# A change to a kernel

A Trainium2 kernel in raw Bass for eight cores. Each change is traced through the code before it is run; then its result is given, and at the end why.

## The inputs

From the reference program:

~~~python
kernel_name = 'mk_seq_preln_d1_jaxref_2048_a7bc33'
def setup_inputs(seed: int = 0):
    np.random.seed(seed)
    _w = jnp.asarray
    def _L0_attn_setup():
        import jax, jax.numpy as jnp
        import numpy as np
        import math
        B, T, D = (2, 2048, 2048)
        H, G, DQ, DV = (16, 4, 128, 128)
        REP = H // G
        ROPE_THETA = 10000.0
        def _rope(x):
            t = x.shape[2]
            inv_freq = 1.0 / ROPE_THETA ** (jnp.arange(0, DQ, 2, dtype=jnp.float32) / DQ)
            freqs = jnp.arange(t, dtype=jnp.float32)[:, None] * inv_freq[None, :]
            freqs = jnp.repeat(freqs, 2, axis=-1)
            cos, sin = (jnp.cos(freqs), jnp.sin(freqs))
            x2 = x.reshape(*x.shape[:-1], DQ // 2, 2)
            rot = jnp.stack([-x2[..., 1], x2[..., 0]], axis=-1).reshape(x.shape)
            return x * cos + rot * sin
        def _alibi(t):
            slopes = 2.0 ** (-jnp.arange(1, H + 1, dtype=jnp.float32) * 8.0 / H)
            pos = jnp.arange(t, dtype=jnp.float32)
            diff = jnp.abs(pos[:, None] - pos[None, :])
            return -diff[None, :, :] * slopes[:, None, None]
        key = jax.random.key(seed)
        ks = jax.random.split(key, 5)
        s = 0.02
        return {'hidden_states': jax.random.normal(ks[0], (B, T, D), jnp.float32), 'Wq': jax.random.normal(ks[1], (D, H * DQ), jnp.float32) * s, 'Wk': jax.random.normal(ks[2], (D, G * DQ), jnp.float32) * s, 'Wv': jax.random.normal(ks[3], (D, G * DV), jnp.float32) * s, 'Wo': jax.random.normal(ks[4], (H * DV, D), jnp.float32) * s, 'bo': jnp.zeros((D,), jnp.float32)}
    _L0_attn_in = _L0_attn_setup()
    def _L0_ffn_setup():
        import jax, jax.numpy as jnp
        import numpy as np
        GROUP_SIZE = 64
        def ternary_quant(w_fp32, g=GROUP_SIZE):
            w = w_fp32.astype(jnp.bfloat16)
            w_g = w.reshape(-1, g)
            scale = jnp.clip(jnp.mean(jnp.abs(w_g), axis=-1, keepdims=True), 1e-08, None)
            q = jnp.clip(jnp.round(w_g / scale), -1, 1)
            w_hat = (q * scale).reshape(w.shape)
            return w + jax.lax.stop_gradient(w_hat - w)
        def rms_norm(x):
            eps = jnp.finfo(x.dtype).eps.astype(jnp.float32)
            xf = x.astype(jnp.float32)
            inv = jax.lax.rsqrt(jnp.mean(xf * xf, axis=-1, keepdims=True) + eps)
            return (xf * inv).astype(x.dtype)
        key = jax.random.key(seed)
        k1, k2, k3 = jax.random.split(key, 3)
        B, S, D = (2, 2048, 2048)
        H = 4 * D
        x = jax.random.normal(k1, (B, S, D), dtype=jnp.float32).astype(jnp.bfloat16)
        w_gate_up = jax.random.normal(k2, (2 * H, D), dtype=jnp.float32) * 0.02
        w_proj = jax.random.normal(k3, (D, H), dtype=jnp.float32) * 0.02
        return {'x': x, 'w_gate_up': w_gate_up, 'w_proj': w_proj}
    _L0_ffn_in = _L0_ffn_setup()
    _d = {
        "L0_attn_hidden_states": _L0_attn_in["hidden_states"],
        "L0_attn_Wq": _L0_attn_in["Wq"],
        "L0_attn_Wk": _L0_attn_in["Wk"],
        "L0_attn_Wv": _L0_attn_in["Wv"],
        "L0_attn_Wo": _L0_attn_in["Wo"],
        "L0_attn_bo": _L0_attn_in["bo"],
        "L0_ffn_w_gate_up": _L0_ffn_in["w_gate_up"],
        "L0_ffn_w_proj": _L0_ffn_in["w_proj"],
    }
    _x0 = _d["L0_attn_hidden_states"]
    _d["L0_attn_hidden_states"] = jax.random.normal(jax.random.fold_in(jax.random.key(seed), 1), (2, 4096, 2048), dtype=_x0.dtype)
    del _x0
    return _d
~~~

## The kernel

This version passes the check below. Parts that the changes do not touch are left out, as marked.

~~~python
import numpy as np
import ml_dtypes
from contextlib import ExitStack
import concourse.bass as bass
import concourse.mybir as mybir
F32 = mybir.dt.float32
BF16 = mybir.dt.bfloat16
AF = mybir.ActivationFunctionType
ALU = mybir.AluOpType
AX = mybir.AxisListType
BF = ml_dtypes.bfloat16
SOFTCAP = 30.0
ROPE_THETA = 10000.0
LN_EPS = 1e-5
RMS_EPS = float(np.finfo(np.float32).eps)
SCALE_MIN = float(np.float32(BF(1e-8)))
T, D, H, G, HFF = 4096, 2048, 16, 4, 8192
DC = D // 128
NT, NCH = T // 128, T // 512
ORDER = (2, 0, 3, 4, 1, 5, 6, 7)
NSTEP = 144
NSLOT = 8
OWN = 128 * NSLOT
GW = G * 128
REP = H // G
# ... lines 26 to 28 left out
NBLK = NB1 + DC * 4
BASE = 16512
KB = 1024
CS = 1.0 / (SOFTCAP * float(np.sqrt(128.0)))
SLOPES = [float(np.float32(2.0) ** np.float32(-(h + 1) * 8.0 / H)) for h in range(H)]
def tiles_of(lane):
    return [lane + 4 * k for k in range(8)] + [t for t in range(NT) if t % 4 != lane]
def quad(b):
    return (b, 8 + 3 * b, 9 + 3 * b, 10 + 3 * b)
def wo_dc(n):
    return n if n < DC else 2 * DC - 1 - n
def wo_slot(n):
    return n % 6 if n < DC else (wo_slot(2 * DC - 1 - n) if n < DC + 6 else wo_slot(n - 6))
def wo_loaded(n):
    return n < DC or n >= DC + 6
def wo_count(n):
    return sum(1 for k in range(n + 1) if wo_loaded(k) and wo_slot(k) == wo_slot(n))
GROUPS = ([(blk, tc) for tc in range(2) for blk in range(4)]
          + [(blk, tc) for blk in range(4, NB1) for tc in range(2)])
def done(blk):
    if blk < 4:
        return 5 + blk
    return 2 * blk + 2 if blk < NB1 else 2 * NB1 + blk - NB1 + 1
def gate_count(blk, tc):
    return blk + 1 + tc if blk >= 4 else 2 * tc + blk // 2 + 1
def up_count(blk, tc):
    return blk + tc if blk >= 5 else 2 * tc + blk // 2 + 1
def chunk_items(ci, kinds):
    return [(kind, ci, i) for kind in kinds for i in range(4)]
ITEMS = (chunk_items(0, "TK") + chunk_items(1, "TK") + chunk_items(0, "V") + chunk_items(1, "V")
# ... lines 59 to 61 left out
NPRE = 28
NFRONT = 4
SHARE = [4, 4, 4, 12]
# ... lines 65 to 67 left out
STEPS = [(k, g, b) for k in range(NSLOT) for g in range(G) for b in range(k + 1)]
def place(item):
    return ITEMS.index(item)
def ended(item):
    return sum(1 for it in ITEMS[:place(item) + 1] if it[0] != "T")
def roped(item):
    return sum(1 for it in ITEMS[:place(item)] if it[0] in "KQ")
def valued(item):
    return sum(1 for it in ITEMS[:place(item)] if it[0] == "V")
def queried(item):
    return sum(1 for it in ITEMS[:place(item)] if it[0] == "Q")
def first_bank(item):
    return sum(2 if it[0] == "T" else 1 for it in ITEMS[:place(item)])
BANK_USE = [(it, j) for it in ITEMS for j in range(2 if it[0] == "T" else 1)]
def step_items(n):
    first = NPRE + sum(SHARE[:n])
    return ITEMS[first:first + SHARE[n]]
def diagonals(w):
    return sum(1 for v in range(w + 1) if STEPS[v // 2][0] == STEPS[v // 2][2])
def half_items(w):
    items = step_items(w // 2)
    cut = (len(items) + 1) // 2
    return items[cut:] if w % 2 else items[:cut]
def last_rotation(ci):
    return ("Q", ci, H - 1) if ci in (1, 4) else ("K", ci, 3)
def bf16_parts(v):
    v = np.asarray(v, dtype=np.float32)
    hi = v.astype(BF)
    r = v - hi.astype(np.float32)
    mid = r.astype(BF)
    return [hi, mid, (r - mid.astype(np.float32)).astype(BF)]
def x_slot(n):
    return n % 4 if n < 8 else n % 2
def x_count(n):
    return sum(1 for m in range(n + 1) if x_slot(m) == x_slot(n))
def x_before(n):
    return max([m for m in range(n) if x_slot(m) == x_slot(n)], default=-1)
def host_inputs(ins):
# ... lines 106 to 111 left out
    wvt = np.ascontiguousarray(wv.transpose(1, 0, 2)).reshape(128, DC * GW)
    wq = np.asarray(ins["Wq"], dtype=np.float32).reshape(DC, 128, H, 128)[:, :, :, split]
    wqt = np.ascontiguousarray(wq.transpose(2, 1, 0, 3)).reshape(H * 128, DC * 128)
    bo_fm = np.ascontiguousarray(np.asarray(ins["bo"], dtype=np.float32).reshape(128, DC))
    wo = np.asarray(ins["Wo"], dtype=np.float32).reshape(H, 128, 128, DC)
    wot = np.ascontiguousarray(wo.transpose(3, 1, 0, 2)).reshape(DC * 128, H * 128)
    w1 = np.asarray(ins["w_gate_up"], dtype=np.float32).reshape(2, 4, 128, 16, 128, 16)
    w1t = w1.transpose(1, 3, 0, 4, 5, 2).reshape(NB1 * 128, D)
    w2 = np.asarray(ins["w_proj"], dtype=np.float32).reshape(128, DC, 4, 128, 16)
    w2t = w2.transpose(1, 2, 3, 4, 0).reshape(DC * 4 * 128, 2048)
    wt = np.concatenate([w1t, w2t], axis=0)
    p = np.arange(128, dtype=np.int64)
    slope = np.array(SLOPES, dtype=np.float32)
    biasq = np.zeros((4, 32, H, 128), dtype=BF)
    for r, part in enumerate(bf16_parts(slope)):
        biasq[:, r], biasq[:, 3 + r] = part[:, None], part[:, None]
    for r, part in enumerate(bf16_parts(-slope[:, None] * p[None, :].astype(np.float32))):
        biasq[:, 6 + r] = part
    biasq = biasq.reshape(128, H * 128)
    in_maps = []
    for c in range(8):
        b, lane = c // 4, c % 4
        tiles = np.array(tiles_of(lane))
        order = (tiles[:, None] * 128 + p[None, :]).reshape(-1)
        qall = order[:OWN]
        xs = x[b][order, :]
        ang = order.astype(np.float64)[None, :] * inv[:, None]
        cos_fm = np.concatenate([np.cos(ang), np.cos(ang)]).astype(np.float32)
        sin_fm = np.concatenate([np.sin(ang), -np.sin(ang)]).astype(np.float32)
        near = np.array([tiles[t] - tiles[0] for t in quad(0)])
        dist = (128 * near[None, :, None] + p[:, None, None] - p[None, None, :]).reshape(128, 512)
        biask = np.zeros((4, 32, 8, 128), dtype=BF)
        biask[:, 0:3] = (128 * near[:, None] - 512 * np.arange(8)[None, :]).astype(BF)[:, None, :, None]
        biask[:, 3:6] = p.astype(BF)
        biask[:, 6:9] = 1.0
        biask = biask.reshape(128, 1024)
        in_maps.append(dict(
            x_all=xs, wq=wqt, wk=wkt, wv=wvt,
            wo=wot, bo_fm=bo_fm, wt=wt,
            cos_fm=cos_fm, sin_fm=sin_fm,
            ident=np.eye(128, dtype=BF), ones_sq=np.ones((128, 128), dtype=BF),
            blk4=np.kron(np.eye(32, dtype=np.float32), np.ones((4, 4), dtype=np.float32)).astype(BF),
            x_ofm=np.ascontiguousarray(
                xs[:OWN, :].T.reshape(128, DC, OWN).transpose(1, 0, 2)).reshape(D, OWN),
            biask=biask, biasq=biasq, causal=(dist <= 0).astype(BF),
        ))
    return in_maps
def assemble(results):
    out = np.empty((2, T, D), dtype=np.float32)
    for c in range(8):
        b, lane = c // 4, c % 4
        qall = (np.array(tiles_of(lane)[:NSLOT])[:, None] * 128 + np.arange(128)[None, :]).reshape(-1)
        out[b, qall, :] = results[c]["out_fm"].reshape(DC, 128, OWN).transpose(2, 1, 0).reshape(OWN, D)
    return out
SEMS = ("const wk0 wk1 wk2 wk3 wv atab tab xt0 xt1 xt2 xt3 wq0 wq1 wq2 bns bna half vareps rstd lnout ltp levac proj rope vevac "
        "qk tanh expo mask pv cevac dcopy recip ctx "
        "wo0 wo1 wo2 wo3 wo4 wo5 xin0 xin1 xin2 xin3 womm wores x1copy x1sq x1stat s2small s2rs ln2 x1store "
        "raw0 raw1 raw2 raw3 wpart wtot wsc wabs wsgn wmask wmul wq grp gate up sq sqmm "
        "r2small r2ln r2rs x1ld0 x1ld1 oscale oadd out0 out1").split()
class Prog:
    pass
def build():
    nc = bass.Bass("TRN2", target_bir_lowering=False)
    P = Prog()
    P.nc = nc
    top = ExitStack()
    EI, EO = "ExternalInput", "ExternalOutput"
    ap = {}
    for n_, sh, dt_, kd in [
        ("x_all", [T, D], F32, EI),
        ("wq", [H * 128, DC * 128], F32, EI), ("wk", [G * 128, D], F32, EI),
        ("wv", [128, DC * GW], F32, EI), ("wo", [H * 128, D], F32, EI),
        ("bo_fm", [128, DC], F32, EI),
        ("wt", [NBLK * 128, 2048], F32, EI), ("x_ofm", [D, OWN], F32, EI),
        ("cos_fm", [128, T], F32, EI), ("sin_fm", [128, T], F32, EI),
        ("ident", [128, 128], BF16, EI), ("ones_sq", [128, 128], BF16, EI), ("blk4", [128, 128], BF16, EI),
        ("biask", [128, 1024], BF16, EI), ("biasq", [128, H * 128], BF16, EI), ("causal", [128, 512], BF16, EI),
        ("out_fm", [D, OWN], F32, EO),
        ("x1s", [D, OWN], F32, "Internal"),
    ]:
        ap[n_] = nc.dram_tensor(n_, sh, dt_, kind=kd).ap()
    P.ap = ap
    P.s = {s: top.enter_context(nc.semaphore(s)) for s in SEMS}
    P.pq = top.enter_context(nc.psum_tensor("pq4", [128, 2048], F32))
    P.p4 = top.enter_context(nc.psum_tensor("pf4t", [128, 512], F32))
    P.p5 = top.enter_context(nc.psum_tensor("pf5t", [128, 512], F32))
    P.p6 = top.enter_context(nc.psum_tensor("pf6t", [128, 512], F32))
    P.p7 = top.enter_context(nc.psum_tensor("pf7t", [128, 512], F32))
    b = {}
    P.b = b
    def at(off, name, shape, dtype):
        b[name] = nc.alloc_sbuf_tensor_at(name, shape, dtype, offset=BASE + off)
        size = shape[1] * (4 if dtype == F32 else 2)
        end = off + (size + 31) // 32 * 32
        assert BASE + end <= 229344, name
        return end
# ... lines 208 to 228 left out
    o = at(o, "rt2", [128, 512], F32)
    for n_ in ("cos", "sin"):
        o = at(o, n_, [128, 512], F32)
    o = at(o, "biasq_sb", [128, H * 128], BF16)
    assert o <= 169 * KB
# ... lines 234 to 247 left out
    for i in range(6):
        o = at(o, f"wob{i}", [128, H * 128], BF16)
    for n_ in ("smm", "smv", "smr", "tmpw0"):
        o = at(o, n_, [128, 512], F32)
    o = at(o, "x1", [128, DC * OWN], F32)
    assert o <= 169 * KB
    o = 201 * KB
    for i in (0, 1):
        o = at(o, f"x1b{i}", [128, 512], BF16)
        o = at(o, f"x1q{i}", [128, 512], BF16)
    o = at(o, "tmpw1", [128, 512], F32)
    o = 2 * KB
    for i in (0, 1):
        o = at(o, f"wpart{i}", [128, 128], F32)
    for i in range(4):
        o = at(o, f"wsc{i}", [128, 128], BF16)
        o = at(o, f"wth{i}", [128, 128], BF16)
    for i in (0, 1):
        o = at(o, f"sq{i}", [128, OWN], BF16)
    o = at(o, "ln2x", [128, DC * OWN], BF16)
    for i in range(4):
        o = at(o, f"raw{i}", [128, 2048], BF16)
    for i in range(4):
        o = at(o, f"aw{i}", [128, 2048], BF16)
    o = at(o, "hn", [128, NH2 * OWN], BF16)
    o = at(9 * KB, "rbc", [128, OWN], F32)
    for i in (0, 1):
        o = at(o, f"x1l{i}", [128, OWN], F32)
        o = at(o, f"obuf{i}", [128, 512], F32)
    block = top.enter_context(nc.Block())
    block.tensor(lambda e: pe_program(e, P))
    block.scalar(lambda e: act_program(e, P))
    block.vector(lambda e: dve_program(e, P))
    block.gpsimd(lambda e: pool_program(e, P))
    block.sync(lambda e: sp_program(e, P))
    top.close()
    return nc
def pf(P, i, tw=512):
    if i < 4:
        return P.pq[:, i * 512: i * 512 + tw]
    return (P.p4, P.p5, P.p6, P.p7)[i - 4][:, 0:tw]
def own(P, name, dc, tc):
    return P.b[name][:, dc * OWN + tc * 512: dc * OWN + tc * 512 + 512]
def key_tile(P, g, st):
    o = (st // 4) * 2048 + g * 512 + (st % 4) * 128
    return P.b["kfm"][:, o:o + 128]
def value_tile(P, st):
    o = (7 - st // 4) * 2048 + (st % 4) * 512
    return P.b["vtm"][:, o:o + 512]
def q_cols(P, k, g):
    o = k * 2048 + g * 512
    return P.b["qctx"][:, o:o + 512]
def ctx_half(P, hc, tc):
    return P.b["qctx"][:, tc * 8192:(tc + 1) * 8192].rearrange("p (k f) -> p k f", f=2048)[:, :, hc * 128:hc * 128 + 128]
def lnfm(P, ci):
    return P.b["lnfm1" if ci == 0 else "lnfm0"]
def probs(P, w, i):
    return P.b[f"pr{w % 4}"][:, i * 512:(i + 1) * 512]
def chunk(P, k, c):
    return P.b[f"aw{k % 4}"][:, c * 128:(c + 1) * 128]
def sum_bank(P, k):
    return pf(P, (6 if k < 4 else 4) + k % 2)
def pe_program(e, P):
    s, b, pq = P.s, P.b, P.pq
    ident, ones = b["ident_sb"], b["ones_sq_sb"]
    e.wait_ge(s["const"], 64)
    def wait_bank(u):
        if u >= 2:
            (kind, ci, i), j = BANK_USE[u - 2]
            if kind == "T":
                e.wait_ge(s["levac"], 2 * (4 * ci + i) + j + 1)
            elif kind == "V":
                e.wait_ge(s["vevac"], valued((kind, ci, i)) + 1)
            else:
                e.wait_ge(s["rope"], 4 * roped((kind, ci, i)) + 3)
    def project(item):
# ... lines 324 to 337 left out
        bank = pf(P, 6 + u % 2)
        wait_bank(u)
        if kind == "Q":
            n = queried(item)
            e.wait_ge(s[f"wq{n % 3}"], 16 * (n // 3 + 1))
            for dc in range(DC):
                m = e.matmul(bank, b[f"wqh{n % 3}"][:, dc * 128:(dc + 1) * 128], ln[:, dc * 512:(dc + 1) * 512],
# ... lines 345 to 360 left out
    def scores(w):
# ... lines 362 to 367 left out
        for j in range(2):
            r = 32 * (2 * half + j)
            e.matmul(pf(P, 2 * half + j), b["biask_sb"][r:r + 32, (k - bq) * 128:(k - bq + 1) * 128],
                     b["biasq_sb"][r:r + 32, g * 512:(g + 1) * 512], start=True, stop=False)
        e.wait_ge(s["rope"], 4 * roped(("Q", 4 if k >= 4 else 1, 4 * g + 3)) + 4)
        last = max(ORDER.index(st // 4) for st in quad(bq))
        e.wait_ge(s["rope"], 4 * roped(("K", last, g)) + 4)
# ... lines 375 to 378 left out
    def weighted(w):
        n, half = divmod(w, 2)
        k, g, bq = STEPS[n]
        if bq == k:
            e.wait_ge(s["mask"], diagonals(w))
        else:
            e.wait_ge(s["expo"], w + 1)
        if bq == 0 and half == 0 and n:
            e.wait_ge(s["cevac"], 4 * k + g)
            e.wait_ge(s["dcopy"], 4 * k + g)
        last = max(ORDER.index(st // 4) for st in quad(bq))
        e.wait_ge(s["vevac"], valued(("V", last, 3)) + 1)
        first, end = bq == 0 and half == 0, bq == k and half == 1
        for j in range(2):
            e.matmul(P.p4[:], value_tile(P, quad(bq)[2 * half + j])[:, g * 128:(g + 1) * 128], probs(P, w, j),
                     start=first and j == 0, stop=end and j == 1)
        for j in range(2):
            m = e.matmul(P.p5[:], ones[:], probs(P, w, j), start=first and j == 0, stop=end and j == 1)
        m.then_inc(s["pv"], 1)
    for item in ITEMS[:NPRE]:
# ... lines 399 to 401 left out
    for w in range(2 * NSTEP):
        if w < 2 * NFRONT and w % 2 == 0:
            for item in step_items(w // 2):
                project(item)
        if w + 2 < 2 * NSTEP:
            scores(w + 2)
        if w >= 2 * NFRONT:
            for item in half_items(w):
                project(item)
        if w:
            weighted(w - 1)
    weighted(2 * NSTEP - 1)
    e.wait_ge(s["ctx"], 32)
    def block_sum(k):
        e.wait_ge(s["wabs"], k + 1)
        if k == 4:
            e.wait_ge(s["s2small"], 2)
        if k >= 2:
            e.wait_ge(s["wsc"], 2 * (k - 2) + 1)
        for c in range(4):
            m = e.matmul(sum_bank(P, k), b["blk4_sb"][:], b[f"aw{k % 4}"][:, c * 512:(c + 1) * 512],
                         start=(c == 0), stop=(c == 3))
        m.then_inc(s["wtot"], 1)
    def ln2_stat(n):
        tc, dc = divmod(n, DC)
        e.wait_ge(s["x1copy"], n + 1)
        if n == DC:
            e.wait_ge(s["wsc"], 8)
        e.matmul(pf(P, 4 + 2 * tc), b["ones_sq_sb"][:], b[f"x1b{n % 2}"][:], start=(dc == 0), stop=(dc == DC - 1))
        e.wait_ge(s["x1sq"], n + 1)
        e.matmul(pf(P, 5 + 2 * tc), b["ones_sq_sb"][:], b[f"x1q{n % 2}"][:], start=(dc == 0), stop=(dc == DC - 1)
                 ).then_inc(s["x1stat"], 1)
    for n in range(2 * DC):
        tc = n // DC
        wo = b[f"wob{wo_slot(n)}"]
        e.wait_ge(s[f"wo{wo_slot(n)}"], 16 * wo_count(n))
        if n >= 4:
            e.wait_ge(s["wores"], n - 3)
        for hc in range(H):
            m = e.matmul(pf(P, n % 4), wo[:, hc * 128:(hc + 1) * 128], ctx_half(P, hc, tc),
                         start=(hc == 0), stop=(hc == H - 1))
        m.then_inc(s["womm"], 1)
        if n in (5, 8, 11, 14):
            block_sum((n - 5) // 3)
        if n >= 2:
            ln2_stat(n - 2)
    def square_sum(hc):
        e.wait_ge(s["sq"], hc + 1)
        if hc == 0:
            e.wait_ge(s["s2small"], 6)
        for tc in range(2):
            m = e.matmul(pf(P, 6 + tc), b["ones_sq_sb"][:], b[f"sq{hc % 2}"][:, tc * 512: tc * 512 + 512],
                         start=(hc == 0), stop=(hc == NH2 - 1))
        m.then_inc(s["sqmm"], 1)
    for g, (blk, tc) in enumerate(GROUPS):
        if tc == 0 or blk < 4:
            e.wait_ge(s["wq"], blk + 1)
        if g < 4:
            e.wait_ge(s["wores"], 29 + g)
        else:
            pb, pt = GROUPS[g - 4]
            if pb % 2:
                e.wait_ge(s["up"], up_count(pb, pt))
            else:
                e.wait_ge(s["gate"], gate_count(pb, pt))
        for c in range(DC):
            if g == 0 or g == 4:
                e.wait_ge(s["ln2"], 32 * tc + 2 * c + 2)
            m = e.matmul(pf(P, g % 4), chunk(P, blk, c), own(P, "ln2x", c, tc), start=(c == 0), stop=(c == DC - 1))
            if c == (12 if blk < 4 else 4) and tc == 1 and blk >= 1:
                block_sum(blk + 3)
            if c == 8:
                if g == 0:
                    ln2_stat(30)
                    ln2_stat(31)
                if blk >= 4 and blk % 2 == 0 and tc == 0:
                    square_sum(blk // 2 - 2)
        m.then_inc(s["grp"], 1)
    for k in range(NB1, NBLK):
        db, sb = divmod(k - NB1, 4)
        e.wait_ge(s["wq"], k + 1)
        if sb == 0:
            if db == 0:
                e.wait_ge(s["gate"], gate_count(NB1 - 2, 1))
            elif db == 1:
                e.wait_ge(s["up"], up_count(NB1 - 1, 1))
            else:
                e.wait_ge(s["oscale"], 2 * (db - 1))
        for c in range(16):
            hc = 16 * sb + c
            for tc in range(2):
                if db == 0 and c == 15:
                    e.wait_ge(s["up"], up_count(2 * hc + 1, tc))
                m = e.matmul(pf(P, 2 * (db % 2) + tc), chunk(P, k, c), own(P, "hn", hc, tc),
                             start=(hc == 0), stop=(hc == NH2 - 1))
            if c == 7 and k in (NB1, NB1 + 2):
                square_sum(k // 2 - 2)
            if c == 10 and k + 3 < NBLK:
                block_sum(k + 3)
        m.then_inc(s["grp"], 1)
def act_program(e, P):
    s, b = P.s, P.b
    def project(item):
        kind, ci, i = item
        u = first_bank(item)
        if kind == "T":
            n = 4 * ci + i
            if i == 0 and ci >= 2:
                e.wait_ge(s["proj"], ended(item))
            for j in range(2):
                e.wait_ge(s["ltp"], 2 * n + j + 1)
                e.copy(out=lnfm(P, ci)[:].rearrange("p (dc n) -> p dc n", n=512)
                       [:, 8 * j:8 * j + 8, i * 128:(i + 1) * 128],
                       in_=pf(P, 6 + (u + j) % 2).bitcast(BF16).rearrange("p (k n) -> p k n", n=128)
                       ).then_inc(s["levac"], 1)
        elif kind == "V":
            e.wait_ge(s["proj"], ended(item))
            e.activation(out=value_tile(P, 4 * ORDER[ci] + i), in_=pf(P, 6 + u % 2), func=AF.Copy
                         ).then_inc(s["vevac"], 1)
    def leave(n):
        k, g, bq = STEPS[n]
        e.wait_ge(s["pv"], 2 * n + 2)
        e.activation(out=q_cols(P, k, g), in_=P.p4[:], func=AF.Copy).then_inc(s["cevac"], 1)
        if n >= 1:
            e.wait_ge(s["ctx"], 4 * k + g)
        e.activation(out=b["dsb"][:], in_=P.p5[:], func=AF.Copy).then_inc(s["dcopy"], 1)
    for item in ITEMS[:NPRE]:
        project(item)
    def expo(w):
        e.wait_ge(s["tanh"], w + 1)
        if w >= 4:
            e.wait_ge(s["pv"], w - 3)
        e.activation(out=b[f"pr{w % 4}"][:], in_=b[f"u{w % 2}"][:], func=AF.Exp, scale=SOFTCAP).then_inc(s["expo"], 1)
    for w in range(2 * NSTEP):
# ... lines 536 to 539 left out
        e.activation(out=b[f"u{half}"][:], in_=P.pq[:, half * 1024:(half + 1) * 1024], func=AF.Tanh, scale=CS
                     ).then_inc(s["tanh"], 1)
        if w and not (w <= 2 * NFRONT and half == 0):
            expo(w - 1)
        if w < 2 * NFRONT:
# ... lines 545 to 559 left out
    def weight_parts(k):
        e.wait_ge(s[f"raw{k % 4}"], 16 * (k // 4 + 1))
        if k >= 4:
            e.wait_ge(s["grp"], done(k - 4))
        e.activation(out=b[f"aw{k % 4}"][:], in_=b[f"raw{k % 4}"][:], func=AF.Abs).then_inc(s["wabs"], 1)
        e.wait_ge(s["wabs"], k + 1)
        e.activation(out=b[f"raw{k % 4}"][:], in_=b[f"raw{k % 4}"][:], func=AF.Sign).then_inc(s["wsgn"], 1)
    def half_rstd(tc):
        e.wait_ge(s["s2small"], 4 * tc + 4)
        e.activation(out=b["smr"][:], in_=b["smv"][:], func=AF.Ln).then_inc(s["s2rs"], 1)
        e.wait_ge(s["s2rs"], 2 * tc + 1)
        e.activation(out=b["smr"][:], in_=b["smr"][:], func=AF.Exp, scale=-0.5).then_inc(s["s2rs"], 1)
    def square(hc):
        e.wait_ge(s["up"], up_count(2 * hc + 1, 1))
        if hc >= 2:
            e.wait_ge(s["sqmm"], hc - 1)
        e.activation(out=b[f"sq{hc % 2}"][:], in_=b["hn"][:, hc * OWN:(hc + 1) * OWN], func=AF.Square
                     ).then_inc(s["sq"], 1)
    for n in range(2 * DC):
        tc = n // DC
# ... lines 580 to 589 left out
    half_rstd(1)
    for g, (blk, tc) in enumerate(GROUPS):
        if blk % 2 == 0:
            hc = blk // 2
            e.wait_ge(s["grp"], g + 1)
            if hc == 12 and tc == 0:
                e.wait_ge(s["ln2"], 4 * DC)
                e.wait_ge(s["x1store"], 32 * DC)
            e.activation(out=own(P, "hn", hc, tc), in_=pf(P, g % 4), func=AF.Silu).then_inc(s["gate"], 1)
        if tc == 1:
            weight_parts(blk + 4)
            if blk % 2 == 0 and blk >= 2:
                square(blk // 2 - 1)
    for k in range(NB1, NBLK):
        if k == NB1 + 3:
            for tc in range(2):
                rb = b["rbc"][:, tc * 512: tc * 512 + 512]
                e.wait_ge(s["r2small"], tc + 1)
                e.activation(out=rb, in_=rb, func=AF.Ln).then_inc(s["r2ln"], 1)
                e.wait_ge(s["r2ln"], tc + 1)
                e.activation(out=rb, in_=rb, func=AF.Exp, scale=-0.5).then_inc(s["r2rs"], 1)
        if k + 4 < NBLK:
            weight_parts(k + 4)
        if k == NB1:
            square(k // 2 - 1)
def dve_program(e, P):
    s, b = P.s, P.b
    def group_scales(k):
        e.wait_ge(s["wtot"], k + 1)
        e.reduce_sum(b[f"wpart{k % 2}"][:].unsqueeze(2), sum_bank(P, k).rearrange("p (c j) -> p j c", c=4), axis=AX.X
                     ).then_inc(s["wpart"], 1)
        e.wait_ge(s["wpart"], k + 1)
        e.tensor_scalar(b[f"wsc{k % 4}"][:], b[f"wpart{k % 2}"][:], 1.0 / 64, SCALE_MIN, ALU.mult, ALU.max
                        ).then_inc(s["wsc"], 1)
        e.wait_ge(s["wsc"], 2 * k + 1)
        e.tensor_scalar(b[f"wth{k % 4}"][:], b[f"wsc{k % 4}"][:], 0.5, None, ALU.mult).then_inc(s["wsc"], 1)
    def ternary(k):
        a3 = b[f"aw{k % 4}"][:].rearrange("p (c j) -> p c j", c=16)
        e.wait_ge(s["wsc"], 2 * k + 2)
        e.wait_ge(s["wabs"], k + 1)
        e.tensor_tensor(a3, a3, b[f"wth{k % 4}"][:].unsqueeze(1).broadcast_to([128, 16, 128]), ALU.is_gt
                        ).then_inc(s["wmask"], 1)
        e.wait_ge(s["wmask"], k + 1)
        e.tensor_tensor(a3, a3, b[f"wsc{k % 4}"][:].unsqueeze(1).broadcast_to([128, 16, 128]), ALU.mult
                        ).then_inc(s["wmul"], 1)
        e.wait_ge(s["wmul"], k + 1)
        e.wait_ge(s["wsgn"], k + 1)
        e.tensor_mul(b[f"aw{k % 4}"][:], b[f"aw{k % 4}"][:], b[f"raw{k % 4}"][:]).then_inc(s["wq"], 1)
    def x_stats(n):
        x, st, mv = b[f"xt{x_slot(n)}"], b[f"bst{n % 2}"], b[f"mv{n % 4}"]
        e.wait_ge(s[f"xt{x_slot(n)}"], 16 * x_count(n))
        if n >= 2:
            e.wait_ge(s["bna"], n - 1)
        if n >= 4:
            e.wait_ge(s["lnout"], n - 3)
        for c in range(4):
            e.bn_stats(st[:, 6 * c:6 * c + 6], x[:, 512 * c:512 * c + 512]).then_inc(s["bns"], 1)
        e.wait_ge(s["bns"], 4 * n + 4)
        e.bn_aggr(mv[:], st[:]).then_inc(s["bna"], 1)
    def x_normal(n):
        e.wait_ge(s["rstd"], n + 1)
        if n >= 2:
            e.wait_ge(s["ltp"], 2 * (n - 2) + 2)
        e.tensor_scalar(b[f"ln1tm{n % 2}"][:], b[f"xt{x_slot(n)}"][:], b[f"mv{n % 4}"][:, 0:1], b[f"rs{n % 4}"][:],
                        ALU.subtract, ALU.mult).then_inc(s["lnout"], 1)
    def project(item):
        kind, ci, i = item
# ... lines 657 to 672 left out
        if r:
            e.wait_ge(s["rope"], 4 * r)
        e.tensor_tensor(b["rt1"][:], ps, cos[:], ALU.mult).then_inc(s["rope"], 1)
        e.tensor_tensor(b["rt2"][0:64, :], ps[64:128, :], sin[64:128, :], ALU.mult).then_inc(s["rope"], 1)
        e.tensor_tensor(b["rt2"][64:128, :], ps[0:64, :], sin[0:64, :], ALU.mult).then_inc(s["rope"], 1)
        e.wait_ge(s["rope"], 4 * r + 3)
        if kind == "K":
# ... lines 680 to 686 left out
    def masked(w):
        pr = b[f"pr{w % 4}"][:].rearrange("p (t h q) -> p t h q", t=2, h=4)
        ca = b["causal_sb"][:, w % 2 * 256: w % 2 * 256 + 256].rearrange("p (t q) -> p t q", t=2)
        e.wait_ge(s["expo"], w + 1)
        e.tensor_tensor(pr, pr, ca.unsqueeze(2).broadcast_to([128, 2, 4, 128]), ALU.mult).then_inc(s["mask"], 1)
    def divide(n):
        k, g, bq = STEPS[n]
        e.wait_ge(s["dcopy"], 4 * k + g + 1)
        e.reciprocal(b["dsb"][:], b["dsb"][:]).then_inc(s["recip"], 1)
        e.wait_ge(s["recip"], 4 * k + g + 1)
        e.tensor_tensor(q_cols(P, k, g), q_cols(P, k, g), b["dsb"][:], ALU.mult).then_inc(s["ctx"], 1)
    x_stats(0)
    x_normal(0)
# ... lines 700 to 721 left out
    def half_moments(tc):
        k = 4 * tc
        e.wait_ge(s["x1stat"], DC * (tc + 1))
        if tc:
            e.wait_ge(s["ln2"], 2 * DC)
        e.tensor_scalar(b["smm"][:], pf(P, 4 + 2 * tc), 1.0 / D, None, ALU.mult).then_inc(s["s2small"], 1)
        e.tensor_scalar(b["smv"][:], pf(P, 5 + 2 * tc), 1.0 / D, LN_EPS, ALU.mult, ALU.add).then_inc(s["s2small"], 1)
        e.wait_ge(s["s2small"], k + 1)
        e.tensor_mul(b["smr"][:], b["smm"][:], b["smm"][:]).then_inc(s["s2small"], 1)
        e.wait_ge(s["s2small"], k + 3)
        e.tensor_sub(b["smv"][:], b["smv"][:], b["smr"][:]).then_inc(s["s2small"], 1)
    def normalize(tc, dc):
        i = DC * tc + dc
        e.wait_ge(s["s2rs"], 2 * tc + 2)
        if i >= 2:
            e.wait_ge(s["ln2"], 2 * i - 2)
        e.tensor_tensor(b[f"tmpw{i % 2}"][:], own(P, "x1", dc, tc), b["smm"][:], ALU.subtract).then_inc(s["ln2"], 1)
        e.wait_ge(s["ln2"], 2 * i + 1)
        e.tensor_tensor(own(P, "ln2x", dc, tc), b[f"tmpw{i % 2}"][:], b["smr"][:], ALU.mult).then_inc(s["ln2"], 1)
    for n in range(2 * DC):
        dc, tc = wo_dc(n), n // DC
        if n < DC and n % 4 == 0:
            e.wait_ge(s[f"xin{n // 4}"], 16)
        e.wait_ge(s["womm"], n + 1)
# ... lines 746 to 748 left out
        if n in (6, 9, 12, 15):
            group_scales(n // 3 - 2)
        if n in (7, 10, 13, 16):
            ternary(n // 3 - 2)
        if n == 18:
            half_moments(0)
        if n >= 20:
            normalize(0, n - 20)
    for dc in range(12, DC):
        normalize(0, dc)
    half_moments(1)
    for dc in range(DC):
        normalize(1, dc)
    def gated(blk, tc):
        h = own(P, "hn", blk // 2, tc)
        g = GROUPS.index((blk, tc))
        e.wait_ge(s["grp"], g + 1)
        e.wait_ge(s["gate"], gate_count(blk - 1, tc))
        e.tensor_mul(h, h, pf(P, g % 4)).then_inc(s["up"], 1)
    gated(1, 0)
    gated(3, 0)
    gated(1, 1)
    for k in range(4, NBLK + 4):
        if k < NBLK:
            group_scales(k)
            ternary(k)
        if k == 5:
            gated(3, 1)
        if 8 <= k < NB1 + 3 and k % 2 == 0:
            gated(k - 3, 0)
            gated(k - 3, 1)
        if k == NB1 + 5:
            e.wait_ge(s["sqmm"], NH2)
            e.wait_ge(s["grp"], done(NB1 - 1))
            for tc in range(2):
                e.tensor_scalar(b["rbc"][:, tc * 512: tc * 512 + 512], pf(P, 6 + tc), 1.0 / HFF, RMS_EPS,
                                ALU.mult, ALU.add).then_inc(s["r2small"], 1)
        if k >= NB1 + 6 and (k - NB1 - 6) % 4 == 0:
            db = (k - NB1 - 6) // 4
            for tc in range(2):
                n = 2 * db + tc
                ob = b[f"obuf{n % 2}"]
                e.wait_ge(s["grp"], done(NB1 + 4 * db + 3))
                e.wait_ge(s["r2rs"], tc + 1)
                if n >= 2:
                    e.wait_ge(s[f"out{n % 2}"], 16 * (n // 2))
                e.tensor_tensor(ob[:], pf(P, 2 * (db % 2) + tc), b["rbc"][:, tc * 512: tc * 512 + 512], ALU.mult
                                ).then_inc(s["oscale"], 1)
                e.wait_ge(s[f"x1ld{db % 2}"], 16 * (db // 2 + 1))
                e.wait_ge(s["oscale"], n + 1)
                e.tensor_add(ob[:], ob[:], b[f"x1l{db % 2}"][:, tc * 512: tc * 512 + 512]).then_inc(s["oadd"], 1)
def pool_program(e, P):
    s, b, ap = P.s, P.b, P.ap
    def load_wq(n):
        h = n % H
        if n >= 3:
            e.wait_ge(s["proj"], ended([it for it in ITEMS if it[0] == "Q"][n - 3]))
        e.dma_start(out=b[f"wqh{n % 3}"][:], in_=ap["wq"][h * 128:(h + 1) * 128, :]).then_inc(s[f"wq{n % 3}"], 16)
    def x_rstd(n):
        e.wait_ge(s["bna"], n + 1)
        if n >= 4:
            e.wait_ge(s["lnout"], n - 3)
        e.tensor_scalar(b[f"rs{n % 4}"][:], b[f"mv{n % 4}"][:, 1:2], LN_EPS, None, ALU.add).then_inc(s["vareps"], 1)
        e.wait_ge(s["vareps"], n + 1)
        e.tensor_tensor(b[f"rs{n % 4}"][:], b[f"rs{n % 4}"][:], b["mhalf"][:], ALU.pow).then_inc(s["rstd"], 1)
    e.memset(b["mhalf"][:], -0.5).then_inc(s["half"], 1)
    e.wait_ge(s["half"], 1)
    def load_wk(g):
        e.dma_start(out=b["wkb"][:, g * D:(g + 1) * D], in_=ap["wk"][g * 128:(g + 1) * 128, :]
                    ).then_inc(s[f"wk{g}"], 16)
    x_rstd(0)
# ... lines 820 to 825 left out
    for item in ITEMS:
        kind, ci, i = item
        if kind == "T" and 4 * ci + i + 3 < NT:
            x_rstd(4 * ci + i + 3)
            if ci == 0 and i == 1:
                e.dma_start(out=b["wvb"][:], in_=ap["wv"]).then_inc(s["wv"], 16)
            if ci == 0 and i >= 1:
                load_wq(i - 1)
        if kind == "Q" and 1 <= queried(item) < 2 * H - 2:
            load_wq(queried(item) + 2)
    def load_wo(n):
        if n >= 6:
            e.wait_ge(s["womm"], n - 5)
        dc = wo_dc(n)
        e.dma_start(out=b[f"wob{wo_slot(n)}"][:], in_=ap["wo"][dc * 128:(dc + 1) * 128, :]
                    ).then_inc(s[f"wo{wo_slot(n)}"], 16)
    def load_block(k):
        if k >= 4:
            e.wait_ge(s["wq"], k - 3)
        e.dma_start(out=b[f"raw{k % 4}"][:], in_=ap["wt"][k * 128:(k + 1) * 128, :]).then_inc(s[f"raw{k % 4}"], 16)
    e.wait_ge(s["proj"], ended(ITEMS[-1]))
    for n in range(4):
        load_wo(n)
    e.wait_ge(s["ctx"], 32)
    load_block(0)
    load_wo(4)
    load_block(1)
    load_wo(5)
    load_block(2)
    for n in range(6, 2 * DC):
        if wo_loaded(n):
            load_wo(n)
        if n == 8:
            load_block(3)
        if n in (12, 14, 17, 20):
            load_block({12: 4, 14: 5, 17: 6, 20: 7}[n])
    for k in range(8, NBLK):
        load_block(k)
def sp_program(e, P):
    s, b, ap = P.s, P.b, P.ap
    def load_x(n):
        if x_before(n) >= 0:
            e.wait_ge(s["lnout"], x_before(n) + 1)
        o = 512 * ORDER[n // 4] + 128 * (n % 4)
        e.dma_start(out=b[f"xt{x_slot(n)}"][:], in_=ap["x_all"][o:o + 128, :]).then_inc(s[f"xt{x_slot(n)}"], 16)
    def load_tables(ci):
        c = ORDER[ci]
        if ci:
            e.wait_ge(s["rope"], 4 * roped(last_rotation(ci - 1)) + 4)
        for n_ in ("cos", "sin"):
            e.dma_start(out=b[n_][:], in_=ap[n_ + "_fm"][:, c * 512:(c + 1) * 512]).then_inc(s["tab"], 16)
    for n in range(4):
        load_x(n)
    for src, dst in [("ident", "ident_sb"), ("blk4", "blk4_sb"), ("ones_sq", "ones_sq_sb"), ("bo_fm", "bo_fm_sb")]:
        e.dma_start(out=b[dst][:], in_=ap[src]).then_inc(s["const"], 16)
    load_tables(0)
    e.wait_ge(s["wk2"], 16)
    for n in range(4, 8):
        load_x(n)
    for src in ("biask", "biasq", "causal"):
        e.dma_start(out=b[src + "_sb"][:], in_=ap[src]).then_inc(s["atab"], 16)
    load_tables(1)
    for n in range(8, NT):
        load_x(n)
        if n % 4 == 3:
            load_tables(n // 4)
    def store_out(db, tc):
        n = 2 * db + tc
        e.wait_ge(s["oadd"], n + 1)
        e.dma_start(out=ap["out_fm"][db * 128:(db + 1) * 128, tc * 512: tc * 512 + 512], in_=b[f"obuf{n % 2}"][:]
                    ).then_inc(s[f"out{n % 2}"], 16)
    e.wait_ge(s["ctx"], 32)
    for i in range(4):
        e.dma_start(out=b["x1"][:].rearrange("p (dc n) -> p dc n", n=OWN)[:, 4 * i:4 * i + 4, :],
                    in_=ap["x_ofm"][512 * i:512 * i + 512, :].rearrange("(dc p) n -> p dc n", p=128)
                    ).then_inc(s[f"xin{i}"], 16)
    for n in range(2 * DC):
        dc, tc = wo_dc(n), n // DC
        e.wait_ge(s["wores"], n + 1)
        e.dma_start(out=ap["x1s"][dc * 128:(dc + 1) * 128, tc * 512: tc * 512 + 512], in_=own(P, "x1", dc, tc)
                    ).then_inc(s["x1store"], 16)
    e.wait_ge(s["x1store"], 32 * DC)
    e.wait_ge(s["grp"], done(NB1 - 1))
    for db in range(DC):
        if db >= 2:
            e.wait_ge(s["oadd"], 2 * (db - 1))
        e.dma_start(out=b[f"x1l{db % 2}"][:], in_=ap["x1s"][db * 128:(db + 1) * 128, :]
                    ).then_inc(s[f"x1ld{db % 2}"], 16)
        if db >= 1:
            for tc in range(2):
                store_out(db - 1, tc)
    for tc in range(2):
        store_out(DC - 1, tc)
    e.wait_ge(s["out0"], 256)
    e.wait_ge(s["out1"], 256)
def kernel(L0_attn_hidden_states, L0_attn_Wq, L0_attn_Wk, L0_attn_Wv,
           L0_attn_Wo, L0_attn_bo, L0_ffn_w_gate_up, L0_ffn_w_proj):
    from concourse.bass_utils import run_bass_kernel_spmd
    ins = dict(
        x=np.asarray(L0_attn_hidden_states, dtype=np.float32),
        Wq=np.asarray(L0_attn_Wq, dtype=np.float32),
        Wk=np.asarray(L0_attn_Wk, dtype=np.float32),
        Wv=np.asarray(L0_attn_Wv, dtype=np.float32),
        Wo=np.asarray(L0_attn_Wo, dtype=np.float32),
        bo=np.asarray(L0_attn_bo, dtype=np.float32),
        w_gate_up=np.asarray(L0_ffn_w_gate_up, dtype=np.float32),
        w_proj=np.asarray(L0_ffn_w_proj, dtype=np.float32),
    )
    in_maps = host_inputs(ins)
    nc = build()
    res = run_bass_kernel_spmd(nc, in_maps, core_ids=list(range(8)))
    return assemble(res.results)
~~~

## The check

Each version is built for the chip and then run in the instruction-level simulator with its race detector on. The run must end, and the outputs must be finite and agree with the reference within bounds. A version can fail by a data race, a semaphore race, a deadlock, NaN or inf, wrong values, a read of memory that it has not written, or a refusal by the build. The simulator fills memory that was never written with NaN and refuses most reads of bytes that still belong to an earlier tile. The race detector takes semaphore waits and drains, with what follows from them, as order. Queue order serves between TensorE's matmuls and transposes, except in the row-tile case below; on another engine it does not order a compute instruction's write after an earlier compute instruction's read, whatever the distance. It also counts as data races, when nothing orders them, two engines on one PSUM bank and 32-partition quadrant, reads included; two matmuls from different row tiles of one tiling mode into one bank and quadrant; and two Pool instructions in which different Q7 cores both read or both write the same 16 partitions, the cores being counted from each operand's start partition. A wait on an engine's compute instruction covers its earlier compute instructions. Most reads of SBUF or PSUM bytes last written under another tensor's name are refused, padding included.

## Change 1, to the kernel above

~~~diff
--- before.py
+++ after.py
@@ -151,6 +151,8 @@
             cos_fm=cos_fm, sin_fm=sin_fm,
             ident=np.eye(128, dtype=BF), ones_sq=np.ones((128, 128), dtype=BF),
             blk4=np.kron(np.eye(32, dtype=np.float32), np.ones((4, 4), dtype=np.float32)).astype(BF),
+            blk32=np.kron(np.eye(32, dtype=np.float32), np.ones((4, 1), dtype=np.float32)).astype(BF),
+            spread=np.tile(np.kron(np.eye(32, dtype=np.float32), np.ones((1, 4), dtype=np.float32)), (4, 1)).astype(BF),
             x_ofm=np.ascontiguousarray(
                 xs[:OWN, :].T.reshape(128, DC, OWN).transpose(1, 0, 2)).reshape(D, OWN),
             biask=biask, biasq=biasq, causal=(dist <= 0).astype(BF),
@@ -166,7 +168,7 @@
 SEMS = ("const wk0 wk1 wk2 wk3 wv atab tab xt0 xt1 xt2 xt3 wq0 wq1 wq2 bns bna half vareps rstd lnout ltp levac proj rope vevac "
         "qk tanh expo mask pv cevac dcopy recip ctx "
         "wo0 wo1 wo2 wo3 wo4 wo5 xin0 xin1 xin2 xin3 womm wores x1copy x1sq x1stat s2small s2rs ln2 x1store "
-        "raw0 raw1 raw2 raw3 wpart wtot wsc wabs wsgn wmask wmul wq grp gate up sq sqmm "
+        "raw0 raw1 raw2 raw3 sumc wsl wsplit wpart wtot wsc wabs wsgn wmask wmul wq grp gate up sq sqmm "
         "r2small r2ln r2rs x1ld0 x1ld1 oscale oadd out0 out1").split()
 class Prog:
     pass
@@ -185,6 +187,7 @@
         ("wt", [NBLK * 128, 2048], F32, EI), ("x_ofm", [D, OWN], F32, EI),
         ("cos_fm", [128, T], F32, EI), ("sin_fm", [128, T], F32, EI),
         ("ident", [128, 128], BF16, EI), ("ones_sq", [128, 128], BF16, EI), ("blk4", [128, 128], BF16, EI),
+        ("blk32", [128, 32], BF16, EI), ("spread", [128, 128], BF16, EI),
         ("biask", [128, 1024], BF16, EI), ("biasq", [128, H * 128], BF16, EI), ("causal", [128, 512], BF16, EI),
         ("out_fm", [D, OWN], F32, EO),
         ("x1s", [D, OWN], F32, "Internal"),
@@ -270,6 +273,11 @@
     for i in range(4):
         o = at(o, f"aw{i}", [128, 2048], BF16)
     o = at(o, "hn", [128, NH2 * OWN], BF16)
+    for i in (0, 1):
+        o = at(o, f"wsp{i}", [128, 384], BF16)
+    o = at(o, "wres", [128, 128], F32)
+    o = at(o, "blk32_sb", [128, 32], BF16)
+    o = at(o, "spread_sb", [128, 128], BF16)
     o = at(9 * KB, "rbc", [128, OWN], F32)
     for i in (0, 1):
         o = at(o, f"x1l{i}", [128, OWN], F32)
@@ -422,6 +430,27 @@
             m = e.matmul(sum_bank(P, k), b["blk4_sb"][:], b[f"aw{k % 4}"][:, c * 512:(c + 1) * 512],
                          start=(c == 0), stop=(c == 3))
         m.then_inc(s["wtot"], 1)
+    def slice_sum(k):
+        e.wait_ge(s["wabs"], k + 1)
+        if k == 4:
+            e.wait_ge(s["s2small"], 2)
+            e.wait_ge(s["sumc"], 32)
+        else:
+            e.wait_ge(s["wpart"], k)
+        for i in range(4):
+            m = e.matmul(P.p4[32 * i:32 * i + 32, :], b["blk32_sb"][:], b[f"aw{k % 4}"][:, i * 512:(i + 1) * 512],
+                         start=True, stop=True)
+        m.then_inc(s["wsl"], 1)
+    def spread_sum(k):
+        e.wait_ge(s["wsplit"], 4 * (k - 4) + 4)
+        if k == 4:
+            e.wait_ge(s["s2small"], 2)
+        if k >= 6:
+            e.wait_ge(s["wsc"], 2 * (k - 2) + 1)
+        for c in range(3):
+            m = e.matmul(P.p5[:, k % 2 * 128:k % 2 * 128 + 128], b["spread_sb"][:], b[f"wsp{k % 2}"][:, c * 128:(c + 1) * 128],
+                         start=(c == 0), stop=(c == 2))
+        m.then_inc(s["wtot"], 1)
     def ln2_stat(n):
         tc, dc = divmod(n, DC)
         e.wait_ge(s["x1copy"], n + 1)
@@ -468,8 +497,11 @@
             if g == 0 or g == 4:
                 e.wait_ge(s["ln2"], 32 * tc + 2 * c + 2)
             m = e.matmul(pf(P, g % 4), chunk(P, blk, c), own(P, "ln2x", c, tc), start=(c == 0), stop=(c == DC - 1))
-            if c == (12 if blk < 4 else 4) and tc == 1 and blk >= 1:
-                block_sum(blk + 3)
+            if tc == 1:
+                if c == (6 if blk >= 4 else 13) and blk >= 2:
+                    spread_sum(blk + 2)
+                if c == (1 if blk >= 4 else 11) and blk >= 1:
+                    slice_sum(blk + 3)
             if c == 8:
                 if g == 0:
                     ln2_stat(30)
@@ -496,8 +528,10 @@
                              start=(hc == 0), stop=(hc == NH2 - 1))
             if c == 7 and k in (NB1, NB1 + 2):
                 square_sum(k // 2 - 2)
-            if c == 10 and k + 3 < NBLK:
-                block_sum(k + 3)
+            if c == 8 and k + 3 < NBLK:
+                slice_sum(k + 3)
+            if c == 11 and k + 2 < NBLK:
+                spread_sum(k + 2)
         m.then_inc(s["grp"], 1)
 def act_program(e, P):
     s, b = P.s, P.b
@@ -616,13 +650,23 @@
     s, b = P.s, P.b
     def group_scales(k):
         e.wait_ge(s["wtot"], k + 1)
-        e.reduce_sum(b[f"wpart{k % 2}"][:].unsqueeze(2), sum_bank(P, k).rearrange("p (c j) -> p j c", c=4), axis=AX.X
-                     ).then_inc(s["wpart"], 1)
-        e.wait_ge(s["wpart"], k + 1)
-        e.tensor_scalar(b[f"wsc{k % 4}"][:], b[f"wpart{k % 2}"][:], 1.0 / 64, SCALE_MIN, ALU.mult, ALU.max
+        if k < 4:
+            total = b[f"wpart{k % 2}"][:]
+            e.reduce_sum(total.unsqueeze(2), sum_bank(P, k).rearrange("p (c j) -> p j c", c=4), axis=AX.X
+                         ).then_inc(s["wpart"], 1)
+            e.wait_ge(s["wpart"], k + 1)
+        else:
+            total = P.p5[:, k % 2 * 128:k % 2 * 128 + 128]
+        e.tensor_scalar(b[f"wsc{k % 4}"][:], total, 1.0 / 64, SCALE_MIN, ALU.mult, ALU.max
                         ).then_inc(s["wsc"], 1)
         e.wait_ge(s["wsc"], 2 * k + 1)
         e.tensor_scalar(b[f"wth{k % 4}"][:], b[f"wsc{k % 4}"][:], 0.5, None, ALU.mult).then_inc(s["wsc"], 1)
+    def quarter_sums(k):
+        e.wait_ge(s["wsl"], k - 3)
+        if k >= 6:
+            e.wait_ge(s["wsplit"], 4 * (k - 6) + 4)
+        e.reduce_sum(b[f"wpart{k % 2}"][:].unsqueeze(2), P.p4[:].rearrange("p (c j) -> p j c", c=4), axis=AX.X
+                     ).then_inc(s["wpart"], 1)
     def ternary(k):
         a3 = b[f"aw{k % 4}"][:].rearrange("p (c j) -> p c j", c=16)
         e.wait_ge(s["wsc"], 2 * k + 2)
@@ -768,15 +812,18 @@
     gated(1, 0)
     gated(3, 0)
     gated(1, 1)
+    quarter_sums(4)
     for k in range(4, NBLK + 4):
-        if k < NBLK:
-            group_scales(k)
-            ternary(k)
-        if k == 5:
+        if k == 6:
             gated(3, 1)
         if 8 <= k < NB1 + 3 and k % 2 == 0:
             gated(k - 3, 0)
             gated(k - 3, 1)
+        if k + 1 < NBLK:
+            quarter_sums(k + 1)
+        if k < NBLK:
+            group_scales(k)
+            ternary(k)
         if k == NB1 + 5:
             e.wait_ge(s["sqmm"], NH2)
             e.wait_ge(s["grp"], done(NB1 - 1))
@@ -859,8 +906,27 @@
             load_block(3)
         if n in (12, 14, 17, 20):
             load_block({12: 4, 14: 5, 17: 6, 20: 7}[n])
-    for k in range(8, NBLK):
-        load_block(k)
+    def split_sums(k):
+        n = 4 * (k - 4)
+        part, res, sp = b[f"wpart{k % 2}"], b["wres"], b[f"wsp{k % 2}"]
+        e.wait_ge(s["wpart"], k + 1)
+        if n:
+            e.wait_ge(s["wsplit"], n)
+        if k >= 6:
+            e.wait_ge(s["wtot"], k - 1)
+        e.tensor_scalar(sp[:, 0:128], part[:], 1.0, None, ALU.mult).then_inc(s["wsplit"], 1)
+        e.wait_ge(s["wsplit"], n + 1)
+        e.tensor_tensor(res[:], part[:], sp[:, 0:128], ALU.subtract).then_inc(s["wsplit"], 1)
+        e.wait_ge(s["wsplit"], n + 2)
+        e.tensor_scalar(sp[:, 128:256], res[:], 1.0, None, ALU.mult).then_inc(s["wsplit"], 1)
+        e.wait_ge(s["wsplit"], n + 3)
+        e.tensor_tensor(sp[:, 256:384], res[:], sp[:, 128:256], ALU.subtract).then_inc(s["wsplit"], 1)
+    split_sums(4)
+    split_sums(5)
+    for k in range(8, NBLK + 2):
+        if k < NBLK:
+            load_block(k)
+        split_sums(k - 2)
 def sp_program(e, P):
     s, b, ap = P.s, P.b, P.ap
     def load_x(n):
@@ -904,6 +970,9 @@
         e.wait_ge(s["wores"], n + 1)
         e.dma_start(out=ap["x1s"][dc * 128:(dc + 1) * 128, tc * 512: tc * 512 + 512], in_=own(P, "x1", dc, tc)
                     ).then_inc(s["x1store"], 16)
+    e.wait_ge(s["ln2"], 4 * DC)
+    for n_ in ("blk32", "spread"):
+        e.dma_start(out=b[n_ + "_sb"][:], in_=ap[n_]).then_inc(s["sumc"], 16)
     e.wait_ge(s["x1store"], 32 * DC)
     e.wait_ge(s["grp"], done(NB1 - 1))
     for db in range(DC):
~~~

### Trace

1. The hunks in diff order.
 - `host_inputs`: new `blk32` [128,32] and `spread` [128,128], bf16.
 - `SEMS`: `sumc`, `wsl`, `wsplit`.
 - DRAM declarations for the two constants.
 - SBUF after `hn`: `wsp0/1`, `wres`, `blk32_sb`, `spread_sb`.
 - PE: `slice_sum` (bank 4) and `spread_sum` (bank 5).
 - PE call sites: in the `GROUPS` loop and the projection loop they replace `block_sum` for blocks from 4 on.
 - DVE: `group_scales` reads `P.p5` for k >= 4; new `quarter_sums` reads `P.p4` into `wpart{k%2}`; the main loop is reordered.
 - Pool: `split_sums`, interleaved with `load_block`.
 - SP: two loads into the new constants, counted by `sumc`.

2. Arithmetic. `slice_sum` puts the four-partition sums of columns i*512.. at partitions 32i..32i+31. `quarter_sums` folds four 128-column chunks, so `wpart[32i+m, j]` holds slice i of row group m. `spread[32i+m, p]` is 1 when p//4 = m, so its product sums the four slices for group p//4. That is the same 64-element total as before. The three bf16 parts (high, middle, remainder) carry an fp32 value. Values close.

3. SBUF places. The `wt` reshape gives 4*16*2 = 128 gate/up blocks, hence 64 `hn` columns. From 2 KiB: wpart 1, wsc and wth 2, sq 4, ln2x 32, raw 16, aw 16, hn 128 KiB, ending at 201 KiB. The new tensors take 768+768+512+64+256 = 2368 bytes from there, far below `assert BASE + end <= 229344`. They lie over `x1b0`, `x1q0` and part of `x1b1`. Could a late `ln2_stat` still be reading those? The DMA waits `e.wait_ge(s["ln2"], 4 * DC)`, which follows `half_moments(1)`, which waits `x1stat` 32. `split_sums(4)` waits `wpart` 5, later on DVE than all normalizing. The old reads are finished. The first matmul on `blk32_sb` waits `sumc` 32, which also covers `spread_sb` for later PE instructions. Closed.

4. Legality. The four slice matmuls have K=128 and M=32, with outputs starting at partitions 0, 32, 64, 96: column tiles of one row tile in different quadrants. The Trainium skill's PSUM page says a `first_mm` clears a bank only on the quadrants written, so each `start=True` touches its own. Pool reads SBUF only; DVE takes one PSUM input per instruction. Closed.

5. Bank 4. `slice_sum(4)` waits `s2small` 2, so `half_moments(0)` has read banks 4 and 5. `slice_sum(k)` then waits `wpart` >= k. Counts: `group_scales(0..3)` give 4 and `quarter_sums(4)` gives 5, so `slice_sum(5)` waits exactly for the read of slice 4. `quarter_sums(k)` waits `wsl >= k - 3`; for k=4 that is 1, the first slice. Every write and read of bank 4 alternates under waits. Closed.

6. `wpart`, `wsp`, `wres`. `quarter_sums(4)` rewrites `wpart0`, last read by `group_scales(2)`, whose own `wsc` wait of 5 came earlier on DVE; for k=5 the wait is 7. From k=6 on, `wsplit` >= 4(k-6)+4 covers the Pool reader. `split_sums(k)` waits `wtot` >= k-1, set by `spread_sum(k-2)`, the last reader of that `wsp`. `wres` is guarded by `wsplit` >= n. Within a split each stage waits on the previous one. Closed.

7. Hang check. In block 1, tc=1, slice 4 runs at c=11. In block 2 slice 5 runs at c=11 and spread 4 at c=13. In block 3 slice 6 needs `wpart` 6, from `quarter_sums(5)` at the top of DVE iteration 4, which needs only slice 5. Pool's `split_sums(5)` precedes `load_block(8)`, which waits `wq` 5, given by `ternary(4)` after spread 4. In block 4 slice 7 needs `wpart` 7 from iteration 5, after `ternary(4)`. In a projection block k, slice k+3 needs `quarter_sums(k+2)` from iteration k+1, and spread k+2 needs its split. At NB1+5, the `r2small` writes follow `quarter_sums(NB1+6)`, whose slice runs at PE block NB1+3, with `weight_parts(NB1+6)` issued by ACT before its `r2small` wait. No cycle appears. At the end, `k + 2 < NBLK` lets spread NBLK-1 run at block NBLK-3, and Pool's last split is NBLK-1. Closed.

8. Bank 5. `spread_sum(k)` writes `P.p5[:, k % 2 * 128:...]`; `group_scales(k)` reads the same columns. Both parities now share bank 5, where the old `sum_bank` gave k%2 its own bank. The guard kept is `if k >= 6: e.wait_ge(s["wsc"], 2 * (k - 2) + 1)`, which waits for the reader of block k-2 only. Is the read of block k-1 ordered before the write of block k?

9. First trip, k=5. PE runs `spread_sum(5)` in block 3, tc=1, c=13, writing columns 128–255 on all four quadrants. DVE's `group_scales(4)` reads columns 0–127 of the same bank and needs only `wtot` 5, set by `spread_sum(4)` in block 2. `spread_sum(5)` waits only `wsplit` 8. That follows `split_sums(5)`, which waits `wpart` 6 from `quarter_sums(5)`. In DVE iteration 4 the order is `quarter_sums(k + 1)`, then `group_scales(k)`: the waited instruction precedes the bank 5 read and does not cover it.

10. Other paths for k=5. Block 3 waits `wq` 4, which is `ternary(3)`, and `up_count(3, 0)` = 2, given by the first two `gated` calls; both are earlier on DVE. `slice_sum(6)` waits `wpart` 6, again `quarter_sums(5)`, and `wabs` 7, which goes back through ACT to `grp` 7 and a load released by `wq` 3. Pool adds only `wpart` 6 and its own `wsplit` counts. None reaches `wsc` 9. Nothing orders the read of block 4 against the write of block 5.

11. Middle trip, k=20: PE block 18 waits `wq` 19, slice 21 waits `wpart` 21 (`quarter_sums(20)`, ahead of `group_scales(19)`), and `wsc` 37 is block 18's read. Block 19's read would be `wsc` 39. Pool's `load_block(22)` before `split_sums(20)` waits `wq` 19, again too early. The last, k = NBLK-1, has the same shape: `wsc` covers NBLK-3 only. Disjoint columns do not help: the Trainium skill's PSUM page says a TensorE write and a VectorE read on the same bank and quadrant collide even at different columns.

12. Forecast weighed: values, space, bank 4 and progress all hold. Bank 5 is left with a PE write unordered against a DVE read on every consecutive pair from blocks 4 and 5 on. The missing order does not depend on the schedule, so the race detector should report a PSUM bank conflict at the first pair.

Verdict before the run: it fails with a data race (chance of passing: 5 in 100).

### Result

The version failed with a data race.

~~~text
PsumBankConflict: PSUM bank conflict (core 0): PE WRITE(pf5t) and the earlier DVE READ(pf5t) both use PSUM bank 5, partitions 0-31, and nothing orders them: the earlier instruction is DVE instruction #710 and engine PE is only synchronized with DVE instructions through #709.
Prior Instruction I-20863 : DVE TensorScalarPtr out=[dt.bfloat16@wsc0_106_set:[[128, 128], [1, 128]]] in=[dt.float32@pf5t_set:[[512, 128], [1, 128]], 0.015625, 0.000000010011717677116394] op0=AluOpType.mult reverse0=False op1=AluOpType.max reverse1=False apply_transpose=False is_tensor_scalar_addr=False is_scalar_tensor_tensor=False is_tensor_tensor_scan=False negate_second_output=False  update:S[wsc]++1
Current Instruction I-7152 :  PE Matmult out=[dt.float32@pf5t_set+128:[[512, 128], [1, 128]]] in=[dt.bfloat16@wsp1_127_set:[[384, 128], [1, 128]], dt.bfloat16@spread_sb_130_set:[[128, 128], [1, 128]]] start_tensor_calc=True stop_tensor_calc=False tile_size=(128, 128) tile_position=(0, 0) 
~~~

## Trying a fix

Steps 8 to 10 found this fault: the PE write to pf5t+128 from wsp1 is spread_sum(5), and DVE instruction #710, writing wsc0 from pf5t, is group_scales(4). PE is ordered only through #709. A repair must make spread_sum(k) wait for the bank 5 read of block k-1, hence wsc 2k-1 from k=5 on.

~~~diff
--- before.py
+++ after.py
@@ -446,6 +446,6 @@
         if k == 4:
             e.wait_ge(s["s2small"], 2)
-        if k >= 6:
-            e.wait_ge(s["wsc"], 2 * (k - 2) + 1)
+        if k >= 5:
+            e.wait_ge(s["wsc"], 2 * (k - 1) + 1)
         for c in range(3):
             m = e.matmul(P.p5[:, k % 2 * 128:k % 2 * 128 + 128], b["spread_sb"][:], b[f"wsp{k % 2}"][:, c * 128:(c + 1) * 128],
~~~

The first wsc increment of block k-1 completes the bank 5 read, so the new count orders it before the write. The new risk is a cycle: group_scales(k-1) needs spread_sum(k-1), and quarter_sums(k) ahead of it needs slice_sum(k); PE issues both before spread_sum(k). Of PE, the gated calls and output reads before it need only earlier groups. Bank 4 already alternates. A fault hidden behind the first remains possible, but none is visible. Chance of passing: 88 in 100.

The patched version passed the check.

The patched version passed, so this run found no second fault and no deadlock. It was not run on a chip. The patch cures the fault: `wsc` 2k-1 is the first increment of block k-1, raised by the bank 5 read itself, so no more order is added than that read needs. It gives up the overlap of that read with the next `spread_sum` write. The columns, the bank and the rest of the change stay.

## Why change 1 failed

The deciding rule is the check's: two engines on one PSUM bank and quadrant need an order. The Trainium skill's PSUM page agrees, disjoint columns included. Before the change `sum_bank` gave each parity a bank of its own, so the wait for block k-2 covered the last reader. By that page an overlap on a chip raises `PSUM_COLLISION` and can corrupt the read. Whether the two overlap in time was not run.

The trace in hindsight. The forecast was right, and by the real cause. Step 8 decided it, by asking whether the k-1 read precedes the write; steps 9 and 10 hold and show that `wsplit` 8, `wpart` 6, `wq` 4 and `up` 2 all fall short of `wsc` 9. Step 12 goes too far in saying that every consecutive pair is left unordered. For `spread_sum(NB1+6)`, the `slice_sum(NB1+7)` ahead of it waits `wabs` NB1+8, which ACT raises only after its `r2small` waits, and DVE issues those writes after `group_scales(NB1+5)`. That pair is ordered, and the reported pair is not touched by this. The patched version differs only in the guard, so under the check its pass also bears out the outcome of steps 2 to 7: values, the reused space after `hn`, bank 4, the Pool split and progress.

To carry over. When alternating buffers that one engine writes and another reads are folded into separate columns of one PSUM bank on the same quadrants, recheck the order of each reuse for the bank and quadrant: the write and the read of block k-1 need an order, here the write after the read, by its own wait or by one that covers that read, though the columns are disjoint. Check too whether the DVE instruction actually waited on was issued before or after that read.
